# A change to a kernel

A Trainium2 kernel in raw Bass for eight cores. Each change is traced through the code before it is run; then its result is given, and at the end why.

## The inputs

From the reference program:

~~~python
kernel_name = 'mk_prb_d1_jaxref_1024_12a12c'
~~~

The reference program's inputs, by name, type and shape, before any split over the cores:

~~~text
L0_attn_x: float32 [8, 2048, 1024]
L0_attn_Wq: float32 [1024, 1024]
L0_attn_Wk: float32 [1024, 1024]
L0_attn_Wv: float32 [1024, 1024]
L0_attn_Wproj: float32 [1024, 1024]
L0_attn_lq1: float32 [64]
L0_attn_lk1: float32 [64]
L0_attn_lq2: float32 [64]
L0_attn_lk2: float32 [64]
L0_ffn_gate_w: float32 [8, 1024]
L0_ffn_lb_bias: float32 [8]
L0_ffn_expert_gate_w: float32 [8, 512, 1024]
L0_ffn_expert_up_w: float32 [8, 512, 1024]
L0_ffn_expert_down_w: float32 [8, 1024, 512]
L0_ffn_shared_gate_w: float32 [1024, 1024]
L0_ffn_shared_up_w: float32 [1024, 1024]
L0_ffn_shared_down_w: float32 [1024, 1024]
~~~

## The kernel

This version passes the check below. Parts that the changes do not touch are left out, as marked.

~~~python
import math
import numpy as np
import concourse.bass as bass
import concourse.mybir as mybir
from concourse.alu_op_type import AluOpType as AL
from concourse.bass_utils import run_bass_kernel_spmd
F32 = mybir.dt.float32
BF16 = mybir.dt.bfloat16
I32 = mybir.dt.int32
U32 = mybir.dt.uint32
AF = mybir.ActivationFunctionType
AX = mybir.AxisListType.X
C = 1024
T = 2048
NT = 16
HD = 64
E = 8
NQ = 56
NTILE = 39
# ... lines 20 to 23 left out
SB_LO = 16512
SB_HI = 229368
class Lane:
    def __init__(self, sem):
        self.sem = sem
        self.n = 0
# ... lines 30 to 35 stand in the diff
                continue
# ... lines 37 to 42 stand in the diff
        if not sig:
            self.q.append(fn)
            return None
        self.n += 1
        sem = self.sem
# ... lines 48 to 53 stand in the diff
class Ring:
    def __init__(self, nc, name, depth):
        self.sems = [nc.alloc_semaphore(f"{name}{i}") for i in range(depth)]
        self.cnt = [0] * depth
        self.i = 0
    def _slot(self, lane):
        k = self.i % len(self.sems)
        self.i += 1
        if self.cnt[k]:
            lane.need([(self.sems[k], 16 * self.cnt[k])])
        self.cnt[k] += 1
        return self.sems[k], 16 * self.cnt[k]
    def go(self, lane, out, in_, *toks, **kw):
        lane.need(toks)
        sem, v = self._slot(lane)
        lane.q.append(lambda e: e.dma_start(out, in_, **kw).then_inc(sem, 16))
        return sem, v
    def fn(self, lane, f, *toks):
        lane.need(toks)
        sem, v = self._slot(lane)
        lane.q.append(lambda e: f(e).then_inc(sem, 16))
        return sem, v
    def all(self):
        return [(s, 16 * n) for s, n in zip(self.sems, self.cnt) if n]
class Space:
    def __init__(self, nc, name, lo, hi):
        self.nc, self.name, self.at, self.hi = nc, name, lo, hi
    def take(self, name, shape, dt=F32):
        n = int(np.prod(shape[1:])) * (2 if dt == BF16 else 4)
        t = self.nc.alloc_sbuf_tensor_at(f"{name}", list(shape), dt, offset=self.at).ap()
        self.at += (n + 31) // 32 * 32
        assert self.at <= self.hi, (self.name, name, self.at, self.hi)
        return t
def fl(ap):
    return int(np.prod([s for s in ap.shape[1:]]))
def vw(ap, off, dims, parts=128, p0=0):
    f = fl(ap)
    return bass.AP(ap.tensor, p0 * f + off, [[f, parts]] + dims)
def build_program():
    nc = bass.Bass("TRN2", target_bir_lowering=False)
    def din(name, shape):
        return nc.dram_tensor(name, shape, F32, kind="ExternalInput").ap()
    def dint(name, shape, dt):
        return nc.dram_tensor(name, shape, dt, kind="Internal").ap()
    xloc = din("xloc", [T, C])
    xrem = din("xrem", [NQ, 128, 2048])
    wqkv = din("wqkv", [6, 4, 128, 1024])
# ... lines 101 to 107 left out
    cosd = din("cosd", [128, 16 * HD])
    sind = din("sind", [128, 16 * HD])
# ... lines 110 to 118 left out
    PE = Lane(nc.alloc_semaphore("sPE"))
    V = Lane(nc.alloc_semaphore("sV"))
    S = Lane(nc.alloc_semaphore("sS"))
    G = Lane(nc.alloc_semaphore("sG"))
    SP = Lane(None)
    rings = []
    def ring(name, depth):
        rr = Ring(nc, name, depth)
        rings.append(rr)
        return rr
    psum = nc.alloc_psum_tensor("psum", [128, 8, 512], F32).ap()
    bk = [psum[:, i, :] for i in range(8)]
    psb = psum.bitcast(BF16)
    def bank16(i):
        return psb[:, i, :].rearrange("p (a b) -> p a b", b=128)
    def fence():
        toks = [x.tok for x in (PE, V, S, G)]
        for rr in rings:
            toks += rr.all()
        return toks
    def mm(o, lhsT, rhs, start, stop, *toks, sig=False, skip=False):
        return PE.do(lambda e: e.matmul(o, lhsT, rhs, start=start, stop=stop,
                                        skip_group_check=skip), *toks, sig=sig)
# ... lines 142 to 144 left out
    def tt(lane, o, a, b, op, *toks):
        return lane.do(lambda e: e.tensor_tensor(o, a, b, op), *toks)
    def ts(lane, o, a, s1, s2, op0, op1, *toks):
        if op1 is None:
            return lane.do(lambda e: e.tensor_scalar(o, a, s1, None, op0), *toks)
        return lane.do(lambda e: e.tensor_scalar(o, a, s1, s2, op0, op1), *toks)
    def stt(lane, o, a, s, b, op0, op1, *toks):
        return lane.do(lambda e: e.scalar_tensor_tensor(o, a, s, b, op0, op1), *toks)
    def vcp(o, a, *toks):
        return V.do(lambda e: e.tensor_copy(o, a), *toks)
    def gcp(o, a, *toks):
        return G.do(lambda e: e.tensor_copy(o, a), *toks)
    def scp(o, a, *toks):
        return S.do(lambda e: e.copy(o, a), *toks)
    def act(o, a, func, *toks, **kw):
        return S.do(lambda e: e.activation(o, a, func, **kw), *toks)
    def vsum(o, a, *toks):
        return V.do(lambda e: e.reduce_sum(o, a, axis=AX), *toks)
    def vmax(o, a, *toks):
        return V.do(lambda e: e.tensor_reduce(o, a, AX, AL.max), *toks)
    P = Space(nc, "P", SB_LO, SB_LO + 7 * 1024)
    idb = P.take("idb", [128, 128], BF16)
    ub = P.take("ub", [128, 128], BF16)
    mskb = P.take("mskb", [128, 128], BF16)
    onesb = P.take("onesb", [128, 128], BF16)
    ones32 = P.take("ones32", [128, 128])
    gst = P.take("gst", [128, 8, 17], BF16)
    gw32 = P.take("gw32", [128, 8, 8])
    cpool = P.take("cpool", [128, 4])
    lamneg = P.take("lamneg", [128, 1])
    cs8 = P.take("cs8", [128, 8])
    lb8 = P.take("lb8", [128, 8])
    r8 = P.take("r8", [128, 8])
    wm = P.take("wm", [128, 8])
# ... lines 179 to 185 stand in the diff
    for k, val in enumerate(CONST):
        nc.const_aps.register(F32, val, cpool[:, k:k + 1])
    lo1 = SB_LO + 7 * 1024
    B = Space(nc, "B", lo1, SB_HI)
    wld = [B.take(f"wld{i}", [128, 1024]) for i in range(3)]
    st10 = B.take("st10", [128, 112, 10])
    lo2 = B.at
    xnT = B.take("xnT", [128, 2, 8, T], BF16)
    lo3 = B.at
    wldR = ring("wl", 3)
    wld_free = [None] * 3
    wld_i = [0]
    def wload(src, *toks):
        k = wld_i[0] % 3
        wld_i[0] += 1
# ... lines 201 to 208 stand in the diff
        wld_free[k] = (a, b)
        return a, b
    A = Space(nc, "A1", lo3, SB_HI)
    xr = [A.take(f"xr{i}", [128, C]) for i in range(3)]
# ... lines 213 to 220 stand in the diff
    sqb = A.take("sqb", [128, 512])
    t1b = A.take("t1b", [128, 512])
    t2b = A.take("t2b", [128, 512])
    qrow = [A.take(f"qrow{i}", [128, 2, 512], BF16) for i in range(4)]
    stag = [A.take(f"stag{i}", [128, 4, 2, 256], BF16) for i in range(2)]
# ... lines 226 to 230 left out
    wmn = A.take("wmn", [128, 8])
# ... lines 232 to 236 left out
    cR = ring("c", 6)
    ldx = cR.go(SP, gw32.rearrange("p a b -> p (a b)"), gwd[:, :])
    ldl = cR.go(SP, lb8[:, :], lbd[:, :])
    ldq = cR.go(SP, lq4, lqkd[:, :])
    g0 = G.do(lambda e: e.iota(io_f, [[1, 128]], channel_multiplier=0,
                               allow_small_or_imprecise_dtypes=True))
    g1 = G.do(lambda e: e.iota(io_p, [[0, 128]], channel_multiplier=1,
                               allow_small_or_imprecise_dtypes=True))
    g2 = G.do(lambda e: e.iota(r8[:, :], [[1, 8]], channel_multiplier=0,
                               allow_small_or_imprecise_dtypes=True))
    for k, val in enumerate(CONST):
        V.do(lambda e, k=k, val=val: e.memset(cpool[:, k:k + 1], val))
    V.do(lambda e: e.memset(onesb[:, :], 1.0))
    V.do(lambda e: e.memset(ones32[:, :], 1.0))
    t_id = tt(V, idb[:, :], io_f, io_p, AL.is_equal, g0, g1)
    tt(V, ub[:, :], io_p, io_f, AL.is_lt)
    tk = tt(V, mskb[:, :], io_p, io_f, AL.is_gt)
    ts(V, mskb[:, :], mskb[:, :], -30000.0, None, AL.mult, None, tk)
    ts(V, r8[:, :], r8[:, :], -1.0, 8.0, AL.mult, AL.add, g2)
    tg = vcp(gst[:, :, 0:8], gw32[:, :, :], ldx)
# ... lines 257 to 265 stand in the diff
    xrow_free = [None] * 2
    xT_tok = [None] * NT
    lnT_free = [None, None]
    gl_tok = [None, None]
    ld_x = {}
    def ln_load(t):
# ... lines 272 to 277 stand in the diff
                                                b[:, i * 512:i * 512 + 512]), ld_x[t])
# ... lines 279 to 287 stand in the diff
    def ln_b(t):
        k = t % 2
        hi, lo = ln_hl[t]
        dst = xsR.go(SP, XN[t * 128:t * 128 + 128, :],
                     xrow[k].rearrange("p a b -> p (a b)"), hi, lo)
        for hl in range(2):
            for cci in range(8):
                tk = trp(bank16(3 + hl)[:, cci, :], xrow[k][:, hl, cci * 128:cci * 128 + 128],
                         hi, lo, t_id, lnT_free[hl], sig=cci == 7)
            o = xnT[:, hl, :, t * 128:t * 128 + 128]
            lnT_free[hl] = scp(o, bank16(3 + hl), tk)
        xrow_free[k] = (tk, dst)
        xT_tok[t] = tuple(lnT_free)
    def gate_mm(t):
        n = 0
        gb = bk[7 - t % 2]
        for cci in range(8):
            for hl, g in ((0, 0), (0, 8), (1, 0)):
                tk = mm(gb[:, 0:8], xnT[:, hl, cci, t * 128:t * 128 + 128],
                        gst[:, cci, g:g + 8], n == 0, n == 23, *xT_tok[t], t_set,
                        gl_tok[t % 2], sig=n == 23)
                n += 1
        gl_tok[t % 2] = vcp(lgl[:, t, :], gb[:, 0:8], tk)
    def setup_b():
        tk = tt(V, lsc[:, 0:64], lq4[:, 0:64], lq4[:, 64:128], AL.mult, ldq)
        tk = tt(V, lsc[:, 64:128], lq4[:, 128:192], lq4[:, 192:256], AL.mult)
        tk = vsum(ri8[:, 0, 0:2], lsc.rearrange("p (a b) -> p a b", a=2), tk)
        tk = act(ri8[:, 0, 2:4], ri8[:, 0, 0:2], AF.Exp, tk)
        tk = tt(V, ri8[:, 0, 4:5], ri8[:, 0, 2:3], ri8[:, 0, 3:4], AL.subtract, tk)
        tk = ts(V, lamneg[:, :], ri8[:, 0, 4:5], -1.0, -LAMBDA_INIT, AL.mult, AL.add, tk)
        t_s2 = tk
        for cci in range(8):
            tk = mm(bk[6][:, 0:17], onesb[:, :], gst[:, cci, :], cci == 0, cci == 7,
# ... lines 321 to 345 stand in the diff
        a = vcp(st10[:, 2 * n:2 * n + 2, 0:8], b2[:, :, 0:8], tk)
        vcp(st10[:, 2 * n:2 * n + 2, 8:10], b2[:, :, 16:18])
        rq[n, "st"] = tt(V, st10[:, 2 * n:2 * n + 2, 0:8], st10[:, 2 * n:2 * n + 2, 0:8],
                         b2[:, :, 8:16], AL.add, a)
    rq_at = [0]
    def rq_step():
        n = rq_at[0]
        if n < NQ:
# ... lines 354 to 373 stand in the diff
    vR = ring("v", 2)
    qR = ring("q", 2)
    vrow_free = [None] * 2
    qrow_free = [None] * 4
    stag_free = [None] * 2
# ... lines 379 to 382 left out
    def qkv_mm(s):
        ch, t = divmod(s, 16)
        o = bk[s % 3]
        n = 0
        for cci in range(8):
            for hl, wl in ((0, 0), (0, 1), (1, 0)):
                tk = mm(o, xnT[:, hl, cci, t * 128:t * 128 + 128], wb[ch % 2][:, wl, cci, :],
                        n == 0, n == 23, *(ev.get(s - 3) or ()), *wb_tok[ch, cci // 2], *xT_tok[t], sig=n == 23)
                n += 1
        if t == 15:
            wb_free[ch % 2] = tk
        return tk
    def v_post(s, pe):
        ch, t = divmod(s, 16)
        k = s % 2
        o4 = bk[s % 3].rearrange("p (a b) -> p a b", b=128)
        hi = scp(vrow[k][:, :, 1, :], o4, pe, vrow_free[k])
        lo = tt(V, vrow[k][:, :, 0, :], o4, vrow[k][:, :, 1, :], AL.subtract, hi, vrow_free[k])
        ev[s] = (hi, lo)
        later.append((s + 1, lambda: v_store(s, k, hi, lo)))
    def v_store(s, k, hi, lo):
        ch, t = divmod(s, 16)
        vrow_free[k] = vR.go(SP, VD[t, :, ch * 4:ch * 4 + 4, :, :], vrow[k][:, :, :, :], hi, lo)
    def qk_post(s, pe):
        ch, t = divmod(s, 16)
# ... lines 408 to 419 left out
        x1 = tt(V, t18, o8, cb, AL.mult, pe, small.get("t1"), *cs_lds)
        tt(V, t28[:, :, 0:32], o8[:, :, 32:64], vw(sins, t * 64, [[0, 8], [1, 32]]), AL.mult)
        x2 = tt(V, t28[:, :, 32:64], o8[:, :, 0:32], vw(sins, t * 64 + 32, [[0, 8], [1, 32]]),
                AL.mult)
        ev[s] = (sq, x2)
        x3 = tt(V, t1b[:, :], t1b[:, :], t2b[:, :], AL.add, x1, x2)
        x3 = tt(V, t18, t18, vw(ri8, k2 * 8, [[1, 8], [0, 64]]), AL.mult, x3, a)
        hi = scp(qrow[k3][:, 0, :], t1b[:, :], x3, qrow_free[k3])
        lo = tt(V, qrow[k3][:, 1, :], t1b[:, :], qrow[k3][:, 0, :], AL.subtract, hi)
        small["t1"] = lo
        later.append((s + 3, lambda: qk_tr(s, k3, hi, lo)))
    def qk_tr(s, k3, hi, lo):
        ch, t = divmod(s, 16)
        kb = s % 2
        tb = bank16(3 + kb)
        for h in range(4):
            for hl in range(2):
                tk = trp(tb[:, h * 2 + hl, :], qrow[k3][:, hl, h * 128:h * 128 + 128], hi, lo,
                         trb_free[kb], sig=h == 3 and hl == 1)
        qrow_free[k3] = tk
        pr = (s // 2) % 2
        c0 = (t % 2) * 128
        trb_free[kb] = scp(stag[pr][:, :, :, c0:c0 + 128].rearrange("p a b c -> p (a b) c"), tb,
                           tk, stag_free[pr])
        if t % 2 == 1:
            dd = QD if ch >= 4 else KD
            h0 = (ch % 2) * 4
            dst = bass.AP(dd.tensor, h0 * 2 * 128 * T + (t - 1) * 128,
# ... lines 448 to 455 stand in the diff
    gu_free = [[], [], []]
    ahead = []
    def wq(src, fin):
        if len(ahead) == 3:
            wpop(2)
        ahead.append((fin, *wload(src)))
    def wpop(keep=0):
        while len(ahead) > keep:
            fin, k, tk = ahead.pop(0)
            fin(k, tk)
    def gu_quant(j, g):
        def fin(k, tk):
# ... lines 468 to 485 stand in the diff
        if ch == 0 and t + 4 < NT:
            ln_load(t + 4)
        if ch + 1 < 6 and t % 4 == 0:
            wnext = wload(wqkv[ch + 1, t // 4])
# ... lines 490 to 497 stand in the diff
            gu_free[0] = gu_free[1] = [*x_free, *vrow_free]
        if s in (84, 86, 88, 90):
# ... lines 500 to 512 stand in the diff
        later[:] = [f for f in later if f[0] > s]
        for _, f in now:
            f()
        if ch < 2:
# ... lines 517 to 523 stand in the diff
    dnw = A2.take("dnw", [128, 2, 8, C], BF16)
    sil = [A2.take(f"sil{i}", [128, 512]) for i in range(2)]
    hh = [A2.take(f"hh{i}", [128, 512]) for i in range(2)]
    A2 = Space(nc, "A2t", SB_HI - 8 * 1024 - 24, SB_HI)
    xsb = [A2.take(f"xsb{i}", [128, 512]) for i in range(3)]
    zer = A2.take("zer", [128, 512], BF16)
    RT = Space(nc, "RT", at_rt, at_rt + 32 * 1024)
# ... lines 531 to 544 left out
    io40 = RT.take("rio40", [128, 40])
    til = RT.take("rtil", [128, 8])
    endt = RT.take("rend", [128, 9])
    big = RT.take("rbig", [128, 40, 8])
    e40 = RT.take("re40", [128, 40])
    m40 = RT.take("rm40", [128, 40])
    n40 = RT.take("rn40", [128, 40])
    rt_done = []
# ... lines 553 to 556 left out
    def routing():
        for lane in (G, V, S):
# ... lines 559 to 611 left out
        for _ in range(8):
# ... lines 613 to 621 left out
        vcp(pre.rearrange("p a b -> p (a b)"), bk[7][:, 128:256], pk)
        tk_ = vcp(tot.rearrange("p a b -> p (a b)"), bk[7][:, 256:384], pk)
        d = V.do(lambda e: e.memset(tp[:, 0, :], 0.0))
        for i in range(16):
            d = tt(V, tp[:, i + 1, :], tp[:, i, :], tot[:, i, :], AL.add, d, tk_)
            if i % 6 == 5:
                yield
        for o, k in ((O1, 0), (O2, 1)):
            a = tt(V, L[:, 0:16, :], o[:, 0:16, :], bc_t(wm, 16), AL.mult, wk, rt_done[-1] if k else None)
            rt_done.append(vsum(c12[:, k, :], L[:, 0:16, :], a))
        yield
        a = tt(V, T1[:, 0:16, :].rearrange("p a b -> p (a b)").rearrange("p (a b) -> p a b", b=16),
               vw(tp, 128, [[1, 8], [0, 16]]), vw(io16, 0, [[0, 8], [1, 16]]), AL.is_gt, d, g0)
        a = vsum(til[:, :], T1[:, 0:16, :].rearrange("p a b -> p (a b)").rearrange(
            "p (a b) -> p a b", b=16), a)
        d = V.do(lambda e: e.memset(endt[:, 0:1], 0.0))
        for i in range(8):
            d = tt(V, endt[:, i + 1:i + 2], endt[:, i:i + 1], til[:, i:i + 1], AL.add, d, a)
        yield
        a = ts(V, til[:, :], endt[:, 0:8], 128.0, None, AL.mult, None, d)
        x = tt(V, pre[:, :, :], pre[:, :, :], tp[:, 0:16, :], AL.add)
        x = tt(V, pre[:, :, :], pre[:, :, :], bc_t(til, 16), AL.add, x, a)
        for o, k in ((O1, 0), (O2, 1)):
            a = tt(V, T1[:, 0:16, :], o[:, 0:16, :], pre[:, :, :], AL.mult, x, V.tok)
            a = vsum(q4[:, k * 16:k * 16 + 16], T1[:, 0:16, :], a)
            rt_done.append(vcp(slot[:, k, :], q4[:, k * 16:k * 16 + 16], a))
        yield
        a = tt(V, big[:, :, :], vw(endt, 1, [[0, 40], [1, 8]]), vw(io40, 0, [[1, 40], [0, 8]]),
               AL.is_le, d, gi)
        a = vsum(e40[:, :], big[:, :, :], a)
# ... lines 652 to 665 stand in the diff
    dn_tok = {}
    dn_i = [0]
    def dn_quant():
        i = dn_i[0]
        dn_i[0] += 1
        def fin(k, tk):
            dn_tok[i] = wsplit(k, tk, dnw[:, 0, i, :], dnw[:, 1, i, :], *rt_done)
        wq(wsdn[i], fin)
    zR = ring("z", 2)
    z_i = [0]
    def zero():
        j = z_i[0]
        if j < NTILE:
            z_i[0] += 1
            zR.go(SP, XG[j * 128:j * 128 + 128, :].rearrange("p (a b) -> p a b", b=512),
                  vw(zer, 0, [[0, 4], [1, 512]]), tz[0])
    hT_tok = {}
    gu_last = [None]
    hT_free = [rq[NQ - 1, "pe"]]
# ... lines 685 to 688 left out
    gu_free[2] = [y for x in xrow_free for y in x]
    def gu_step(hf, ic, bl, n):
        j = hf * 8 + ic
        k = n % 2
        c0 = hf * 1024 + bl * 512
# ... lines 694 to 708 left out
        sl = slice(bl * 512, bl * 512 + 512)
        hi = scp(hT[:, ic, 0, sl], hh[k][:, :], b, *hT_free)
        lo = tt(V, hT[:, ic, 1, sl], hh[k][:, :], hT[:, ic, 0, sl], AL.subtract, hi)
# ... lines 712 to 719 left out
    def dn_load(n):
        hf, r = divmod(n, 16)
        co, tl = divmod(r, 8)
# ... lines 723 to 727 left out
        toks = [x for ic in range(8) for bl in range(2) for x in hT_tok[hf, ic, bl]]
# ... lines 729 to 747 left out
    for i in range(2):
        gub.append(nc.alloc_sbuf_tensor_at(f"gub{i}", [128, 8, 2, 1024], BF16,
                                           offset=M0 + i * 48 * 1024).ap())
        dnb.append(nc.alloc_sbuf_tensor_at(f"dnb{i}", [128, 4, 2, 1024], BF16,
                                           offset=M0 + i * 48 * 1024 + 32 * 1024).ap())
# ... lines 753 to 761 left out
    for b, A in enumerate((H0, A3)):
# ... lines 763 to 775 left out
    def head_load(h):
# ... lines 777 to 779 left out
        def go(o, src, *toks):
            return lambda: hd_tok[h].append(hdR.go(SP, o, src, *(hd_free[b] or ()), *toks))
# ... lines 782 to 808 left out
    for hf in range(2):
# ... lines 810 to 849 left out
        for r in range(16):
            co, tl = divmod(r, 8)
            pend = later[:]
            later.clear()
            dn_step(hf, co, tl, hf * 16 + r)
# ... lines 855 to 872 left out
        later.clear()
    while z_i[0] < NTILE:
        zero()
    pe_dn = PE.tok
# ... lines 877 to 884 stand in the diff
    wx_i = [6]
    def expert_piece():
        x, i = divmod(wx_i[0], 6)
        k = wx_i[0] % 2
        wx_i[0] += 1
        if x < E:
            ld = wxR.go(G, wx[:, k, :].rearrange("p (a b) -> p a b", b=1024),
                        bass.AP(wexp.tensor, (x * 12 + 2 * i) * 128 * 1024,
                                [[1024, 128], [128 * 1024, 2], [1, 1024]]), wx_free[k])
            wx_tok.append((x, i, k, ld))
        if len(wx_tok) > 1 or x == E:
            expert_split()
    wx_tok = []
# ... lines 898 to 905 stand in the diff
        b = tt(G, to[:, :, 1, :], src, to[:, :, 0, :], AL.subtract, a)
        wx_free[k] = b
        if i in (3, 5):
            sem = (rd_gu if i == 3 else rd_dn)[x]
            G.need([b])
            G.q.append(lambda e: e.sem_inc(sem, 1))
    A = A3
# ... lines 913 to 921 left out
    A = Space(nc, "A3t", SB_HI - 8 * 1024 - 24, SB_HI)
    xsc = [A.take(f"xsc{i}", [128, 2048], BF16) for i in range(2)]
    f3 = fence()
    G.need(x0_tok)
    G.q.append(lambda e: e.sem_inc(rd_gu[0], 1))
    G.q.append(lambda e: e.sem_inc(rd_dn[0], 1))
    SP.need([pe_dn])
    head_clear(1, pe_dn)
    hd_free[1] = [pe_dn]
    scR = ring("sc", 2)
    sgR = ring("sg", 4)
# ... lines 933 to 938 left out
    def scatter(t):
        k = t % 2
        ld = sc_ld[t]
# ... lines 942 to 961 left out
    def a_s(i):
# ... lines 963 to 965 left out
        c0 = 0 if len(parts) == 2 else parts[0][2]
        for c in range(2):
            for pi, (kt, q0, col, n) in enumerate(parts):
                o = psum[:, b0 + c, col:col + n]
                ks = slice(kt * 128, kt * 128 + 128)
                qsl = slice(qb * 512 + q0, qb * 512 + q0 + n)
                dg = kt >= 4 * qb
                end = c == 1 and pi == len(parts) - 1
# ... lines 974 to 984 left out
    def a_p(i):
        k = i % 3
        parts = items[i][3]
        c0 = 0 if len(parts) == 2 else parts[0][2]
# ... lines 989 to 992 left out
        lo = tt(V, pl[k][:, :, c0:512], p32[k][:, :, c0:512], ph[k][:, :, c0:512], AL.subtract,
                h0, h1)
        p_tok[i] = (h1, lo)
    def a_av(i):
# ... lines 997 to 1001 left out
        for kt, q0, col, n in parts:
            for sub in range(q0 // 128, 4):
                for c in range(2):
# ... lines 1005 to 1008 left out
                    sl = slice(s0, s0 + 128)
                    st = x == 0 and a % 3 == 0
                    end = kt == 4 * qb + sub if sub in (0, 3) else kt == 4 * qb + 1
# ... lines 1012 to 1024 left out
    ep = {}
    def epilogue(i, h, qb, pe):
# ... lines 1027 to 1033 left out
        c0 = scp(ac[:, 0:3, 0:129], av3(4, 3), early, *fr)
# ... lines 1035 to 1038 left out
    def ep_a(i, h, qb, n, k, cs):
        ac, oo = acs[k], oob[k]
        f = 8 * 130
        s0, s1 = vw(ac, 128, [[260, 4]]), vw(ac, 258, [[260, 4]])
# ... lines 1043 to 1067 left out
    def ep_c2(i, h, qb, n, k, r_, hi):
        oo = oob[k]
        for j in range(4):
            sl = slice(j * 128, j * 128 + 128)
            lo = stt(V, obf[k][:, 1, sl], oo[:, j, :], ars[k][:, j:j + 1], obf[k][:, 0, sl],
# ... lines 1073 to 1078 left out
        for hl in range(2):
# ... lines 1080 to 1092 left out
    yb = [C1.take(f"yb{i}", [128, C]) for i in range(2)]
# ... lines 1094 to 1097 left out
    hTm = [C1.take(f"hTm{i}", [128, 2, 4, 128], BF16) for i in range(2)]
    wpb = C1.take("wpb", [128, 8, 2, C], BF16)
    wpl = [C1.take(f"wpl{i}", [128, C]) for i in range(2)]
    oT = [C1.take("oT0", [128, 8, 2, 256], BF16)]
    xgR = ring("xg", 2)
    yR = ring("y", 2)
    gm, dm = {}, {}
    xg_ld = {}
    xgr_free = [None] * 2
    xg_tok = {}
    xt_free = [None, None]
# ... lines 1109 to 1111 left out
    def xg_tr(j):
        k = j % 2
        for hl in range(2):
            for cci in range(8):
                tk = trp(bank16(4 + hl)[:, cci, :], xgr[k][:, hl, cci * 128:cci * 128 + 128],
                         xg_ld[j], xt_free[hl], sig=cci == 7)
            if hl == 0:
                xt_free[0] = scp(xgT[k][:, 0, :, :], bank16(4), tk, gm.get(j - 2))
            else:
                xt_free[1] = vcp(xgT[k][:, 1, :, :], bank16(5), tk, gm.get(j - 2))
        xgr_free[k] = tk
        xg_tok[j] = tuple(xt_free)
    def xg_first():
        m = max(x[0] for x in ep if x[1] == "cp")
        for hl in range(2):
# ... lines 1127 to 1130 left out
        xgr_free[0] = tk
# ... lines 1132 to 1137 left out
    SP.need(f3)
    for i in range(NI):
# ... lines 1140 to 1151 left out
        for _, f in now:
# ... lines 1153 to 1156 left out
            scatter(i // 12)
        if i == NI - 24:
            SP.need(sgR.all())
            xg_load(0)
            xg_load(1)
# ... lines 1162 to 1188 stand in the diff
    def m_gu(j):
# ... lines 1190 to 1195 stand in the diff
            for cci in range(8):
                for hl, wl in ((0, 0), (0, 1), (1, 0)):
                    for g in range(2):
                        x = e.matmul(bk[g], xgT[k][:, hl, cci, :],
                                     gub[p][:, cci, wl, g * 512:g * 512 + 512],
                                     start=cci == 0 and hl == 0 and wl == 0,
                                     stop=cci == 7 and hl == 1)
            x.then_inc(sem, 1)
        pe_either(j, body)
# ... lines 1205 to 1210 stand in the diff
        a = act(msl[:, :], bk[0], AF.Silu, tk, mo.get("ms"))
        b = tt(V, mh[:, :], msl[:, :], bk[1], AL.mult, a, tk, mo.get("mh"))
        gt_free[0], gt_free[1] = a, b
        mo["ms"] = b
        hi = scp(hro[k][:, 0, :], mh[:, :], b, mo.get((j - 2, "ht")))
        lo = tt(V, hro[k][:, 1, :], mh[:, :], hro[k][:, 0, :], AL.subtract, hi)
        mo["mh"] = lo
        mo[j, "hl"] = (hi, lo)
# ... lines 1219 to 1237 stand in the diff
            for ic in range(4):
                for hl, wl in ((0, 0), (0, 1), (1, 0)):
                    for co in range(2):
                        x = e.matmul(bk[2 + co], hTm[k][:, hl, ic, :],
                                     dnb[p][:, ic, wl, co * 512:co * 512 + 512],
                                     start=ic == 0 and hl == 0 and wl == 0,
                                     stop=ic == 3 and hl == 1)
            x.then_inc(sem, 1)
        pe_either(j, body)
# ... lines 1247 to 1258 stand in the diff
        later.pop(0)[1]()
    od_all = odR.all()
    f4 = fence()
    G.need(f4)
    while wx_i[0] <= 6 * E:
        expert_piece()
    wpR = ring("wp", 2)
    wpl_free = [None, None]
    wp_all = []
    oTR = ring("ot", 2)
    oT_tok = {}
    oT_free = [None, None]
    def o_load(t):
        kk = (t // 2) % 2
        oT_tok[t // 2] = oTR.go(SP, oT[kk].rearrange("p a b c -> p (a b) c"), bass.AP(
# ... lines 1274 to 1281 stand in the diff
        if j == NTILE - 6:
# ... lines 1283 to 1321 stand in the diff
        for i in range(2):
            tks.append(gyR.fn(G, lambda e, i=i: e.indirect_dma_start(
                out=gy[k][i][:, :], out_offset=None, in_=YD[:, :],
                in_offset=bass.IndirectOffsetOnAxis(ap=slot[:, i, t:t + 1], axis=0)), gy_free[k]))
        gy_tok[t] = tks
    def f_mm(t):
        kk = (t // 2) % 2
        k = t % 2
        c0 = (t % 2) * 128
        tks = []
        for co in range(2):
# ... lines 1333 to 1339 stand in the diff
            tks.append(tk)
        oT_free[kk] = tk
        a = stt(V, fx[k][:, :], gy[k][0][:, :], c12[:, 0, t:t + 1], fx[k][:, :], AL.mult, AL.add,
                *gy_tok[t], fx_tok[t])
        a = stt(V, fx[k][:, :], gy[k][1][:, :], c12[:, 1, t:t + 1], fx[k][:, :], AL.mult, AL.add, a)
# ... lines 1345 to 1351 stand in the diff
        fx_free[t % 2] = ouR.go(SP, out[t * 128:t * 128 + 128, :], fx[t % 2][:, :], b)
    f_load(0)
    f_load(1)
    for t in range(NT):
# ... lines 1356 to 1359 left out
        if t + 2 < NT:
            f_load(t + 2)
    for rr in rings:
        SP.need(rr.all())
    with nc.Block("main") as blk:
        blk.tensor(PE.run)
        blk.vector(V.run)
        blk.scalar(S.run)
        blk.gpsimd(G.run)
        blk.sync(SP.run)
    return nc
_CACHE = {}
def _tile(a):
    return a.reshape(-1, 128, a.shape[1])
def _prep_inputs(inputs):
# ... lines 1375 to 1377 left out
    ch = []
    for name in ("Wv", "Wk", "Wq"):
        wt = f[f"L0_attn_{name}"].T
        for co in range(2):
# ... lines 1382 to 1431 left out
~~~

## The check

Each version is built for the chip and then run in the instruction-level simulator with its race detector on. The run must end, and the outputs must be finite and agree with the reference within bounds. A version can fail by a data race, a semaphore race, a deadlock, NaN or inf, wrong values, a read of memory that it has not written, or a refusal by the build. The simulator fills memory that was never written with NaN and refuses most reads of bytes that still belong to an earlier tile.

## Change 1, to the kernel above

~~~diff
--- before.py
+++ after.py
@@ -30,6 +30,7 @@
         self.q = []
         self.seen = {}
         self.tok = None
+        self.waits = set()
     def need(self, toks):
         for tk in toks:
             if tk is None:
@@ -37,6 +38,7 @@
             h, v = tk
             if self.seen.get(id(h), 0) < v:
                 self.seen[id(h)] = v
+                self.waits.add(len(self.q))
                 self.q.append(lambda e, h=h, v=v: e.wait_ge(h, v))
     def do(self, fn, *toks, sig=True):
         self.need(toks)
@@ -48,6 +50,24 @@
         self.q.append(lambda e: fn(e).then_inc(sem, 1))
         self.tok = (sem, self.n)
         return self.tok
+    def unless(self, reg, val, q0, n0):
+        part = list(enumerate(self.q))[q0:]
+        self.q = self.q[:q0]
+        kept = [fn for i, fn in part if i in self.waits]
+        self.waits = {i for i in self.waits if i < q0}
+        n1 = self.n
+        def f(e):
+            with e.If_eq(reg(), val):
+                for fn in kept:
+                    fn(e)
+                if n1 > n0:
+                    if n0:
+                        e.wait_ge(self.sem, n0)
+                    e.sem_inc(self.sem, n1 - n0)
+            with e.Else():
+                for _, fn in part:
+                    fn(e)
+        self.q.append(f)
     def run(self, e):
         for fn in self.q:
             fn(e)
@@ -179,7 +199,6 @@
     lgl = P.take("lgl", [128, 16, 8])
     c12 = P.take("c12", [128, 2, 16])
     slot = P.take("slot", [128, 2, 16], U32)
-    tabE = P.take("tabE", [128, 40], I32)
     tabN = P.take("tabN", [128, 40], I32)
     tab2 = P.take("tab2", [128, 40], I32)
     CONST = [LN_EPS, RMS_EPS, 64.0 * RMS_EPS, LOG_OML]
@@ -201,8 +220,12 @@
         tk = wldR.go(SP, wld[k][:, :], src, *(wld_free[k] or ()), *toks)
         return k, tk
     def wsplit(k, tk, hi, lo, *toks):
-        a = scp(hi, wld[k].rearrange("p (a b) -> p a b", b=hi.shape[-1])
-                if len(hi.shape) == 3 else wld[k][:, :], tk, *toks)
+        a = wsplit_hi(k, tk, hi, *toks)
+        return wsplit_lo(k, tk, hi, lo, a, *toks)
+    def wsplit_hi(k, tk, hi, *toks):
+        return scp(hi, wld[k].rearrange("p (a b) -> p a b", b=hi.shape[-1])
+                   if len(hi.shape) == 3 else wld[k][:, :], tk, *toks)
+    def wsplit_lo(k, tk, hi, lo, a, *toks):
         src = (wld[k].rearrange("p (a b) -> p a b", b=hi.shape[-1])
                if len(hi.shape) == 3 else wld[k][:, :])
         b = tt(V, lo, src, hi, AL.subtract, a, tk, *toks)
@@ -213,8 +236,8 @@
     vrow = [A.take(f"vrow{i}", [128, 4, 2, 128], BF16) for i in range(2)]
     at_xrow = A.at
     xrow = [A.take(f"xrow{i}", [128, 2, C], BF16) for i in range(2)]
-    xqb = [A.take(f"xqb{i}", [128, 8, 256], BF16) for i in range(4)]
-    xqs = [A.take(f"xqs{i}", [128, 8, 256], BF16) for i in range(4)]
+    xqb = [A.take(f"xqb{i}", [128, 8, 256], BF16) for i in range(5)]
+    xqs = [A.take(f"xqs{i}", [128, 8, 256], BF16) for i in range(3)]
     wb = [A.take(f"wb{i}", [128, 2, 8, 512], BF16) for i in range(2)]
     coss = A.take("coss", [128, 16, HD])
     sins = A.take("sins", [128, 16, HD])
@@ -257,9 +280,11 @@
     tt(V, gst[:, :, 8:16], gw32[:, :, :], gst[:, :, 0:8], AL.subtract, tg)
     V.do(lambda e: e.memset(gst[:, :, 16:17], 1.0))
     t_set = V.tok
-    cR.go(SP, coss.rearrange("p a b -> p (a b)"), cosd[:, :])
-    cs_ld = cR.go(SP, sins.rearrange("p a b -> p (a b)"), sind[:, :])
-    cs_lds = cR.all()
+    cs_lds = []
+    def cs_load():
+        cR.go(SP, coss.rearrange("p a b -> p (a b)"), cosd[:, :])
+        cR.go(SP, sins.rearrange("p a b -> p (a b)"), sind[:, :])
+        cs_lds.extend(cR.all())
     xrR = ring("xr", 3)
     xsR = ring("xs", 2)
     x_free = [None] * 3
@@ -272,6 +297,11 @@
         ld_x[t] = xrR.go(SP, xr[t % 3][:, :], xloc[t * 128:t * 128 + 128, :], x_free[t % 3])
     ln_hl = {}
     def ln_a(t):
+        ln_a1(t)
+        ln_a2(t)
+        ln_a3(t)
+    ln_sc = {}
+    def ln_a1(t):
         b, k = xr[t % 3], t % 2
         for i in range(2):
             tk = V.do(lambda e, i=i: e.bn_stats(lnst[:, k, i * 6:i * 6 + 6],
@@ -279,9 +309,15 @@
         tk = V.do(lambda e: e.bn_aggr(lnmv[:, k, :], lnst[:, k, :]), tk)
         s1 = act(lnr[:, k, 0:1], lnmv[:, k, 1:2], AF.Ln, tk, t_set, bias=LN_EPS)
         s1 = act(lnr[:, k, 0:1], lnr[:, k, 0:1], AF.Exp, s1, scale=-0.5)
+        ln_sc[t] = (s1, tk)
+    def ln_a2(t):
+        b, k = xr[t % 3], t % 2
         xn = ts(V, b[:, :], b[:, :], lnmv[:, k, 0:1], lnr[:, k, 0:1],
-                AL.subtract, AL.mult, s1, tk)
-        hi = scp(xrow[k][:, 0, :], b[:, :], xn, *(xrow_free[k] or ()))
+                AL.subtract, AL.mult, *ln_sc[t])
+        ln_hl[t] = scp(xrow[k][:, 0, :], b[:, :], xn, *(xrow_free[k] or ()))
+    def ln_a3(t):
+        b, k = xr[t % 3], t % 2
+        hi = ln_hl[t]
         lo = tt(V, xrow[k][:, 1, :], b[:, :], xrow[k][:, 0, :], AL.subtract, hi)
         x_free[t % 3] = lo
         ln_hl[t] = (hi, lo)
@@ -321,25 +357,26 @@
                     t_s2, gl_tok[1], sig=cci == 7)
         tk = vcp(ri8[:, 1, :], bk[6][:, 0:8], tk)
         gl_tok[1] = tt(V, cs8[:, :], ri8[:, 1, :], bk[6][:, 8:16], AL.add, tk)
-    xqR = ring("xq", 4)
+    xqR = ring("xq", 5)
     rq = {}
     def rq_load(n):
-        rq[n, "ld"] = xqR.go(G, xqb[n % 4].rearrange("p a b -> p (a b)"), xrem[n],
-                             rq.get((n - 4, "pe")), rq.get((n - 4, "cv")))
+        first = xT_tok[11] if n == 0 else ()
+        rq[n, "ld"] = xqR.go(G, xqb[n % 5].rearrange("p a b -> p (a b)"), xrem[n],
+                             rq.get((n - 5, "pe")), rq.get((n - 5, "cv")), *first)
     def rq_conv(n):
-        rq[n, "cv"] = act(xqs[n % 4][:, :, :], xqb[n % 4][:, :, :], AF.Square, rq[n, "ld"],
-                          rq.get((n - 4, "pe")))
+        rq[n, "cv"] = act(xqs[n % 3][:, :, :], xqb[n % 5][:, :, :], AF.Square, rq[n, "ld"],
+                          rq.get((n - 3, "pe")))
     def rq_mm(n):
-        k = n % 4
+        kb, ks = n % 5, n % 3
         bb = bk[5 + n % 2]
         for i in range(2):
             for cci in range(8):
-                mm(bb[:, i * 32:i * 32 + 17], xqb[k][:, cci, i * 128:i * 128 + 128],
+                mm(bb[:, i * 32:i * 32 + 17], xqb[kb][:, cci, i * 128:i * 128 + 128],
                    gst[:, cci, :], cci == 0, cci == 7, rq[n, "ld"], rq[n, "cv"], rq.get((n - 2, "st")),
                    *gl_tok)
             for cci in range(8):
                 tk = mm(bb[:, i * 32 + 17:i * 32 + 18],
-                        xqs[k][:, cci, i * 128:i * 128 + 128], onesb[:, 0:1],
+                        xqs[ks][:, cci, i * 128:i * 128 + 128], onesb[:, 0:1],
                         cci == 0, cci == 7, sig=cci == 7)
         rq[n, "pe"] = tk
         b2 = bb[:, 0:64].rearrange("p (a b) -> p a b", b=32)
@@ -354,20 +391,22 @@
             rq_load(n)
         if 0 <= n - 2 < NQ:
             rq_conv(n - 2)
-        if 0 <= n - 3 < NQ:
-            rq_mm(n - 3)
+        if 0 <= n - 4 < NQ:
+            rq_mm(n - 4)
         rq_at[0] += 1
     wb_tok = {}
     wb_free = [None, None]
     def w_quant(ch, i):
         w_split(ch, i, *wload(wqkv[ch, i]))
+    def w_center(k, tk):
+        x3 = wld[k].rearrange("p (a b) -> p a b", b=128)
+        a = vsum(wmn[:, :], x3, tk, V.tok)
+        a = ts(V, wmn[:, :], wmn[:, :], -1.0 / 128.0, None, AL.mult, None, a)
+        return tt(V, x3, x3, vw(wmn, 0, [[1, 8], [0, 128]]), AL.add, a)
     def w_split(ch, i, k, tk):
         o = wb[ch % 2]
         if ch < 2:
-            x3 = wld[k].rearrange("p (a b) -> p a b", b=128)
-            a = vsum(wmn[:, :], x3, tk, V.tok)
-            a = ts(V, wmn[:, :], wmn[:, :], -1.0 / 128.0, None, AL.mult, None, a)
-            tk = tt(V, x3, x3, vw(wmn, 0, [[1, 8], [0, 128]]), AL.add, a)
+            tk = w_center(k, tk)
         wb_tok[ch, i] = wsplit(k, tk, o[:, 0, 2 * i:2 * i + 2, :], o[:, 1, 2 * i:2 * i + 2, :],
                                wb_free[ch % 2])
     ev = {}
@@ -448,8 +487,6 @@
                           [[T, 128], [128 * T, 8], [1, 256]])
             tok = trb_free[kb]
             stag_free[pr] = qR.go(SP, dst, stag[pr].rearrange("p a b c -> p (a b) c"), tok)
-    ln_load(0)
-    ln_load(1)
     A2 = Space(nc, "A2", lo3, SB_HI)
     guw = [A2.take(f"guw{i}", [128, 2, 2, 8, 128], BF16) for i in range(3)]
     gu_tok = {}
@@ -468,18 +505,41 @@
             b = guw[j % 3]
             gu_tok[j, g] = wsplit(k, tk, b[:, 0, g, :, :], b[:, 1, g, :, :], *gu_free[j % 3])
         wq(wsgu[j % 8, g], fin)
-    wq0 = [wload(wqkv[0, i]) for i in range(2)]
+    w0, c0 = {}, {}
+    def w0_hi(i):
+        w0[i, "hi"] = wsplit_hi(w0[i][0], c0[i], wb[0][:, 0, 2 * i:2 * i + 2, :])
+    def w0_lo(i):
+        wb_tok[0, i] = wsplit_lo(w0[i][0], c0[i], wb[0][:, 0, 2 * i:2 * i + 2, :],
+                                 wb[0][:, 1, 2 * i:2 * i + 2, :], w0[i, "hi"])
+    ln_load(0)
+    w0[0] = wload(wqkv[0, 0])
+    w0[1] = wload(wqkv[0, 1])
+    ln_load(1)
+    w0[2] = wload(wqkv[0, 2])
     ln_load(2)
-    ln_a(0)
+    ln_a1(0)
+    c0[0] = w_center(*w0[0])
+    ln_a2(0)
+    w0_hi(0)
+    c0[1] = w_center(*w0[1])
+    w0_hi(1)
+    ln_a3(0)
     ln_b(0)
-    w_split(0, 0, *wq0[0])
-    w_split(0, 1, *wq0[1])
-    w_quant(0, 2)
-    ln_a(1)
-    ln_b(1)
+    w0_lo(0)
+    w0[3] = wload(wqkv[0, 3])
+    w0_lo(1)
+    c0[2] = w_center(*w0[2])
+    ln_a1(1)
+    w0_hi(2)
+    ln_a2(1)
+    w0_lo(2)
     ln_load(3)
-    w_quant(0, 3)
+    c0[3] = w_center(*w0[3])
+    ln_a3(1)
+    w0_hi(3)
+    w0_lo(3)
     ln_a(2)
+    gate_mm(0)
     due = 0.0
     for s in range(96):
         ch, t = divmod(s, 16)
@@ -490,8 +550,8 @@
         if ch + 1 < 6 and t % 4 == 2:
             w_split(ch + 1, t // 4, *wnext)
         if s >= 16:
-            due += 59.0 / 78.0
-            while due >= 1.0 and rq_at[0] < NQ + 3:
+            due += 60.0 / 78.0
+            while due >= 1.0 and rq_at[0] < NQ + 4:
                 due -= 1.0
                 rq_step()
         if s == 84:
@@ -500,13 +560,18 @@
             gu_quant((s - 84) // 4, (s - 84) // 2 % 2)
         if s in (86, 88, 90, 92):
             wpop()
-        if ch == 0 and t + 3 < NT:
+        if ch == 0 and 3 < t + 3 < NT:
             ln_a(t + 3)
         pe = qkv_mm(s)
         if ch == 0:
+            if t == 0:
+                ln_b(1)
+                ln_a(3)
+                cs_load()
+            else:
+                gate_mm(t)
             if t + 2 < NT:
                 ln_b(t + 2)
-            gate_mm(t)
         if s == 4:
             setup_b()
         now = [f for f in later if f[0] <= s]
@@ -517,7 +582,7 @@
             v_post(s, pe)
         else:
             qk_post(s, pe)
-    while rq_at[0] < NQ + 3:
+    while rq_at[0] < NQ + 4:
         rq_step()
     hT = A2.take("hT", [128, 8, 2, 1024], BF16)
     at_rt = A2.at
@@ -652,14 +717,16 @@
         a = ts(V, e40[:, :], e40[:, :], 7.0, None, AL.min, None, a)
         x = V.do(lambda e: e.memset(n40[:, :], 1.0))
         x = tt(V, n40[:, 1:40], e40[:, 1:40], e40[:, 0:39], AL.not_equal, a, x)
-        rt_done.append(vcp(tabE[:, :], e40[:, :], a))
+        x = ts(V, n40[:, :], n40[:, :], -8.0, 8.0, AL.mult, AL.add, x)
+        x = tt(V, n40[:, :], n40[:, :], e40[:, :], AL.max, x)
         rt_done.append(vcp(tabN[:, :], n40[:, :], x))
         yield
-        x = a
-        a = vcp(m40[:, :], e40[:, :], x)
+        a = vcp(m40[:, :], e40[:, :], a)
         for st in range(2, 8, 2):
             y = ts(V, n40[:, :], e40[:, :], float(st), -2.0, AL.is_ge, AL.mult, V.tok)
             a = tt(V, m40[:, :], m40[:, :], n40[:, :], AL.add, a, y)
+        y = ts(V, n40[:, :], io40[:, :], endt[:, 8:9], 2.0, AL.is_ge, AL.mult, V.tok, a)
+        a = tt(V, m40[:, :], m40[:, :], n40[:, :], AL.max, a, y)
         rt_done.append(vcp(tab2[:, :], m40[:, :], a))
         yield
     rt = routing()
@@ -877,8 +944,8 @@
     z_tok = zR.all()
     rd_gu = [nc.alloc_semaphore(f"lg{i}") for i in range(E)]
     rd_dn = [nc.alloc_semaphore(f"ln{i}") for i in range(E)]
-    end_gu = [nc.alloc_semaphore(f"eg{i}") for i in range(E)]
-    end_dn = [nc.alloc_semaphore(f"en{i}") for i in range(E)]
+    end_gu = nc.alloc_semaphore("egu")
+    end_dn = nc.alloc_semaphore("edn")
     wx = nc.alloc_sbuf_tensor_at("wx", [128, 2, 2048], F32, offset=M0 + 96 * 1024).ap()
     wxR = ring("wx", 2)
     wx_free = [None, None]
@@ -898,8 +965,8 @@
     def expert_split():
         x, i, k, ld = wx_tok.pop(0)
         if i in (0, 4) and x >= 2:
-            end = (end_gu if i == 0 else end_dn)[x - 2]
-            G.q.append(lambda e: e.wait_ge(end, 1))
+            end = end_gu if i == 0 else end_dn
+            G.q.append(lambda e: e.wait_ge(end, 2 ** (x - 1)))
         to = gub[x % 2][:, 2 * i:2 * i + 2] if i < 4 else dnb[x % 2][:, 2 * i - 8:2 * i - 6]
         src = wx[:, k, :].rearrange("p (a b) -> p a b", b=1024)
         a = gcp(to[:, :, 0, :], src, ld)
@@ -1162,27 +1229,41 @@
         if i == NI - 8:
             xg_first()
     assert not hjobs
+    regs = []
+    for lane, m in ((PE, 6), (V, 1), (S, 1)):
+        rl = []
+        regs.append(rl)
+        lane.q.append(lambda e, rl=rl, m=m: rl.extend(e.alloc_register(f"rg{i}") for i in range(m)))
+    r_pe, r_v, r_s = regs
+    def pe_regs(j):
+        PE.q.append(lambda e: e.reg_load(r_pe[2 * (j % 3)], tabN[0:1, j:j + 1]))
+        PE.q.append(lambda e: e.reg_load(r_pe[2 * (j % 3) + 1], tab2[0:1, j:j + 1]))
     def pe_expert(j, end, ld):
+        def leaf(e, lo, hi):
+            if hi - lo == 1:
+                e.sem_inc(end, 2 ** lo)
+                e.wait_ge(ld[lo], 1)
+                return
+            mid = (lo + hi) // 2
+            with e.If_lt(r_pe[2 * (j % 3)], mid):
+                leaf(e, lo, mid)
+            with e.Else():
+                leaf(e, mid, hi)
         def f(e):
-            e.reg_load(reg[0], tabN[0:1, j:j + 1])
-            e.reg_load(reg[1], tabE[0:1, j:j + 1])
-            with e.If_eq(reg[0], 1):
-                for x in range(E):
-                    with e.If_eq(reg[1], x):
-                        for y in range(x):
-                            e.sem_inc(end[y], 1)
-                        e.wait_ge(ld[x], 1)
+            with e.If_lt(r_pe[2 * (j % 3)], E):
+                leaf(e, 0, E)
         PE.q.append(f)
-    reg = []
-    PE.q.append(lambda e: reg.extend(e.alloc_register(f"rg{i}") for i in range(3)))
     def pe_either(j, body):
         def f(e):
-            e.reg_load(reg[2], tab2[0:1, j:j + 1])
-            with e.If_eq(reg[2], 1):
+            with e.If_eq(r_pe[2 * (j % 3) + 1], 1):
                 body(e, 1)
             with e.Else():
                 body(e, 0)
         PE.q.append(f)
+    MAYBE = 2 * T // 128
+    def pe_unless(j, q0, n0):
+        if j >= MAYBE:
+            PE.unless(lambda: r_pe[2 * (j % 3) + 1], 2, q0, n0)
     gt_free = [ex_tok[NI - 1], ex_tok[NI - 2]]
     xt_free[:] = [acc_free[0], acc_free[1]]
     mo = {"htf": acc_free[2]}
@@ -1190,6 +1271,7 @@
         k = j % 2
         PE.need([gm.get(j - 1)])
         pe_expert(j, end_gu, rd_gu)
+        q0, n0 = len(PE.q), PE.n
         PE.need([*xg_tok[j], *gt_free])
         sem = PE.sem
         def body(e, p):
@@ -1205,6 +1287,7 @@
         PE.n += 1
         tk = PE.tok = (sem, PE.n)
         gm[j] = tk
+        pe_unless(j, q0, n0)
     def m_post(j):
         k = j % 2
         tk = gm[j]
@@ -1219,19 +1302,24 @@
     def m_ht(j):
         k = j % 2
         tb = bank16(6)
+        q0, n0 = len(PE.q), PE.n
         for hl in range(2):
             for ic in range(4):
                 tk = trp(tb[:, hl * 4 + ic, :], hro[k][:, hl, ic * 128:ic * 128 + 128],
                          *mo[j, "hl"], mo.get("htf"), sig=hl == 1 and ic == 3)
+        pe_unless(j, q0, n0)
         mo[j, "ht"] = tk
-        mo["htf"] = mo[j, "hc"] = scp(hTm[k].rearrange("p a b c -> p (a b c)"), psb[:, 6, :], tk,
-                                      dm.get(j - 2))
+    def m_hc(j):
+        k = j % 2
+        mo["htf"] = mo[j, "hc"] = scp(hTm[k].rearrange("p a b c -> p (a b c)"), psb[:, 6, :],
+                                      mo[j, "ht"], dm.get(j - 2))
     db2 = [ex_tok[NI - 1], ex_tok[NI - 2]]
     yb_free = [None, None]
     def m_dn(j):
         k = j % 2
         PE.need([dm.get(j - 1)])
         pe_expert(j, end_dn, rd_dn)
+        q0, n0 = len(PE.q), PE.n
         PE.need([mo[j, "hc"], *db2])
         sem = PE.sem
         def body(e, p):
@@ -1247,12 +1335,29 @@
         PE.n += 1
         tk = PE.tok = (sem, PE.n)
         dm[j] = tk
-        a = scp(yb[k][:, 0:512], bk[2], tk, yb_free[k])
-        b = vcp(yb[k][:, 512:1024], bk[3], tk, yb_free[k])
+        pe_unless(j, q0, n0)
+    def m_y(j):
+        k = j % 2
+        a = scp(yb[k][:, 0:512], bk[2], dm[j], yb_free[k])
+        b = vcp(yb[k][:, 512:1024], bk[3], dm[j], yb_free[k])
         db2[0], db2[1] = a, b
         mo[j, "y"] = (a, b)
+    def maybe(j, f):
+        if j < MAYBE:
+            f(j)
+            return
+        at = []
+        for lane, r in ((S, r_s), (V, r_v)):
+            lane.q.append(lambda e, r=r: e.reg_load(r[0], tab2[0:1, j:j + 1]))
+            at.append((lane, r, len(lane.q), lane.n))
+        f(j)
+        for lane, r, q0, n0 in at:
+            if len(lane.q) > q0:
+                lane.unless(lambda r=r: r[0], 2, q0, n0)
     def y_store(j):
         yb_free[j % 2] = yR.go(SP, YD[j * 128:j * 128 + 128, :], yb[j % 2][:, :], *mo[j, "y"])
+    pe_regs(0)
+    xg_tr(1)
     m_gu(0)
     while later:
         later.sort(key=lambda z: z[0])
@@ -1274,8 +1379,12 @@
             OD.tensor, t * 128, [[T, 128], [128 * T, 16], [1, 256]]), oT_free[kk])
     for j in range(NTILE):
         if j:
+            if j + 1 < NTILE:
+                xg_tr(j + 1)
+            m_ht(j - 1)
             m_gu(j)
-        m_post(j)
+            maybe(j - 1, m_hc)
+        maybe(j, m_post)
         if j == 2:
             for lane in (V, S, SP):
                 lane.need(f4)
@@ -1283,39 +1392,44 @@
             SP.need(od_all)
             o_load(0)
         if j + 1 < NTILE:
-            xg_tr(j + 1)
-        if j >= 1:
-            m_dn(j - 1)
-        m_ht(j)
+            pe_regs(j + 1)
         if j + 2 < NTILE:
             xg_load(j + 2)
         if j >= 1:
+            m_dn(j - 1)
+            maybe(j - 1, m_y)
             y_store(j - 1)
+        if j == NTILE - 2:
+            oT.append(nc.alloc_sbuf_tensor_at("oT1", [128, 8, 2, 256], BF16, offset=lo1).ap())
+            SP.need(xgr_free)
+            o_load(2)
         if 8 <= j < 16:
             i = j - 8
             ld = wpR.go(SP, wpl[i % 2][:, :], wprj[i], wpl_free[i % 2])
             a = scp(wpb[:, i, 0, :], wpl[i % 2][:, :], ld)
             wp_all.append(tt(V, wpb[:, i, 1, :], wpl[i % 2][:, :], wpb[:, i, 0, :], AL.subtract, a))
             wpl_free[i % 2] = wp_all[-1]
+    m_ht(NTILE - 1)
+    maybe(NTILE - 1, m_hc)
     m_dn(NTILE - 1)
+    maybe(NTILE - 1, m_y)
     y_store(NTILE - 1)
     A = Space(nc, "A5", M0, M0 + 96 * 1024)
-    oT.append(A.take("oT1", [128, 8, 2, 256], BF16))
     gy = [[A.take(f"gy{i}{k}", [128, C]) for k in range(2)] for i in range(2)]
     fx = [A.take(f"fx{i}", [128, C]) for i in range(2)]
-    f5 = fence()
-    for lane in (V, S, SP, G):
-        lane.need(f5)
+    SP.need([PE.tok])
+    G.need([PE.tok, *yR.all()])
     gyR = ring("gy", 4)
     fxR = ring("fx", 2)
     ouR = ring("ou", 2)
     gy_tok, fx_tok = {}, {}
     gy_free = [None, None]
     fx_free = [None, None]
-    pb_free = [*gt_free, *db2]
+    pb_free = [mo["htf"], ep[31, "cp"], *xt_free]
+    p_bank = [6, 7, 4, 5]
     def f_load(t):
         k = t % 2
-        if t % 2 == 0 and t:
+        if t % 2 == 0 and t >= 4:
             o_load(t)
         fx_tok[t] = fxR.go(SP, fx[k][:, :], SH[t * 128:t * 128 + 128, :], fx_free[k])
         tks = []
@@ -1333,7 +1447,7 @@
             m = 0
             for h in range(8):
                 for hl, wl in ((0, 0), (0, 1), (1, 0)):
-                    tk = mm(bk[2 * k + co], oT[kk][:, h, hl, c0:c0 + 128],
+                    tk = mm(bk[p_bank[2 * k + co]], oT[kk][:, h, hl, c0:c0 + 128],
                             wpb[:, h, wl, co * 512:co * 512 + 512], m == 0, m == 23,
                             oT_tok[t // 2], pb_free[2 * k + co], *wp_all, sig=m == 23)
                     m += 1
@@ -1345,7 +1459,7 @@
         gy_free[k] = a
         for co in range(2):
             sl = slice(co * 512, co * 512 + 512)
-            pb_free[2 * k + co] = b = tt(V, fx[k][:, sl], fx[k][:, sl], bk[2 * k + co], AL.add, a,
+            pb_free[2 * k + co] = b = tt(V, fx[k][:, sl], fx[k][:, sl], bk[p_bank[2 * k + co]], AL.add, a,
                                          tks[co])
         later.append(lambda: f_store(t, b))
     def f_store(t, b):
~~~

### Trace

1. Hunks, in order.
- Lane gains `waits`; `need` records wait positions; new `unless` wraps part of a queue in If/Else.
- `tabE` is dropped. `wsplit` is cut into `wsplit_hi` and `wsplit_lo`.
- `xqb` goes 4 to 5 buffers and `xqs` 4 to 3, with ring `xq` at 5.
- The cos/sin loads move into `cs_load`. `ln_a` is cut in three.
- The rq pipeline lags by 4 steps. `w_center` is split out and the prologue is reordered.
- The tables change: `tabN` holds an expert or 8, `tab2` holds parity or 2.
- `end_gu` and `end_dn` become one semaphore each, raised by powers of two.
- Registers are loaded on PE, V and S. `pe_unless` and `maybe` skip unused tiles.
- The MoE loop is reordered. `oT1` moves to `lo1`, and the tail uses banks 6, 7, 4, 5 with narrower fences.

2. Prologue. Does a load overwrite a `wld` slot still in use? `w0[0..2]` take slots 0, 1, 2. `w0[3]` takes slot 0 and is written after `w0_lo(0)`, which sets `wld_free[0] = (a, b)`. `w_center` rewrites `wmn` behind `V.tok`, so the former read is finished. `ln_load(3)` reuses `xr[0]`, and `ln_a3(0)` has already set `x_free[0]`. `ln_load(4)` at s=0 reuses `xr[1]` after `ln_a3(1)`. These hold.

3. Row order. `ln_a(2)` writes `xrow[0]` under `xrow_free[0]` from `ln_b(0)`. At s=0, `ln_b(1)` precedes `ln_a(3)`, so `xrow_free[1]` exists. Then `ln_b(2)` runs. At s=1, `ln_a(4)` finds `xrow_free[0]` set by that `ln_b(2)`. `gate_mm(0)` needs `xT_tok[0]`, which is set. Cos/sin are first used at s=32, long after `cs_lds.extend` at s=0. The `c` ring has used five of six slots.

4. rq. At step m the order is load m, conv m-2, mm m-4. Load m needs "pe" of m-5, issued at step m-1. Conv m-2 writes `xqs[(m-2)%3]` and needs "pe" of m-5, also at step m-1. The drain goes to NQ+4, so mm reaches n=55. Total `xqb`+`xqs` stays at eight buffers, so no growth.

5. Tables. `n40[0]` is 1 by memset, then 1*-8+8 = 0, and max with e40[0] gives the expert. A change gives the expert; an unchanged tile gives 8. For `tab2`, parity is 0 or 1; `is_ge endt[8]` times 2, then max, gives 2 for a tile at or past the total. Each step after the memset of `n40` carries a token or `V.tok`, and `n40` is overwritten only behind a token later than the `tabN` copy. `MAYBE` = 4096/128 = 32, and 4096 assignments fill at least 32 tiles, so lower tiles are never skipped.

6. End semaphores. Does `wait_ge(end, 2 ** (x - 1))` pass too early? Entering experts 0..x-2 sums to at most 2^(x-1)-1; entering x-1 or above reaches it. For x=2 the threshold is 2, met by expert 1. The maximum sum is 255. `PE.need([gm.get(j - 1)])` stands before the increment, so the matmuls on the older buffer are complete. This is sound.

7. `unless` on PE. In the skipping branch the kept waits run, then `e.wait_ge(self.sem, n0)`, then `sem_inc(self.sem, n1 - n0)`. The wait on n0 keeps the raise behind earlier completions. For `m_gu` the waits are on `xg_tok` and `gt_free`, both from earlier work. For `m_ht` the waits are on `hl` and `htf`, also already issued. PE cannot block itself here.

8. `maybe` on S and V. The waits kept are all those of the region, run before the single raise. Is there a region in which S and V feed each other? `m_hc` uses S only. `m_y` has S and V both waiting on `dm[j]` from PE, with no exchange. `m_post` is different:
- `a = act(msl[:, :], bk[0], AF.Silu, tk, mo.get("ms"))` on S;
- `b = tt(V, mh..., AL.mult, a, tk, ...)` on V, waiting for S;
- `hi = scp(hro[k][:, 0, :], mh[:, :], b, ...)` on S, waiting for V;
- `lo = tt(V, hro[k][:, 1, :], ..., hi)` on V, waiting for S.

9. Numbers for a skipped tile. Let S stand at s and V at v before `m_post(j)`. Then a = s+1, b = v+1, hi = s+2, lo = v+2. S's region holds the PE wait, the act, wait V>=v+1, the copy. V's region holds wait S>=s+1 (and any PE wait), the mult, wait S>=s+2, the subtract. In the skipping branch, S runs wait PE, wait V>=v+1, and only then `sem_inc(S, 2)`. V runs wait S>=s+1, wait S>=s+2, and only then `sem_inc(V, 2)`. V is at v until S raises; S is at s until V raises. Neither can move.

10. Could the wait be absent? `need` omits one only if `seen` already covers it. The value v+1 is created inside this region by `tt(V...)`, so S cannot have seen it; likewise s+1 for V. `self.waits.add(len(self.q))` marks the index just before the append, and `enumerate(self.q)` counts from 0, so the waits are truly kept. Could another lane raise S or V? Only `do` and `unless` of the lane itself do so in the printed lines. The cycle stands.

11. Is the branch taken? It needs `tab2` = 2 for some j in 32..38, that is, a total below 39. The total is the sum of eight ceilings of count/128 over 4096 assignments. Thirty-nine needs padding of 7*128 = 896 out of a possible 1016, so nearly every expert must just overflow a tile. With ordinary routing the total is about 36, so j=36, 37 and 38 skip. With j<32 the Else-free path runs, so the hang comes late.

12. Remaining places. `oT1` takes 8*2*256*2 = 8192 bytes at `lo1`, where `wld` held 12288; what else sits there in this phase is in lines left out, though `SP.need(xgr_free)` points at `xgr`. `G.need([PE.tok, *yR.all()])` covers the expert buffers and YD. Banks 6, 7, 4, 5 carry `htf`, `ep[31,"cp"]` and `xt_free`; the copy behind the second is not printed. For a skipped tile `y_store` would write stale, finite rows that nobody gathers.

13. Weighing. Prologue, rq, tables and end semaphores close. The exchange inside `m_post` under `maybe` is circular once waits are hoisted before one combined raise, and it occurs on every schedule for any skipped tile. The build sees only If/Else branches, so the stop is expected in the simulator. The forecast is a deadlock between the scalar and vector engines at the first unused tile.

Verdict before the run: it deadlocks (chance of passing: 5 in 100).

### Result

The version deadlocked.

~~~text
DeadlockException: Deadlock detected!
simulate(): machine quiescent with 5 timeline(s) still parked — deadlock:
  Core 0: ACT waits for DVE, DVE waits for ACT.
  The program has branches, so an instruction said to be still to come may never run.
  Core 0: ACT is stuck at I-39062 (EventSemaphore, just after kernel.py:1351): sV (Sem101) is 2209 and must be >= 2210. DVE I-34828 (EventSemaphore) would add 2, but comes 5 instructions after I-34823, where DVE is stuck; 81 more instructions would add to it.
  Core 0: DVE is stuck at I-34823 (EventSemaphore, just after kernel.py:1351): sS (Sem102) is 1814 and must be >= 1815. ACT I-39064 (EventSemaphore, just before kernel.py:180) would add 2, but comes 2 instructions after I-39062, where ACT is stuck; 23 more instructions would add to it.
  Core 0: SP is stuck at I-41417 (EventSemaphore, just before kernel.py:89): sS (Sem102) is 1814 and must be >= 1817. ACT I-39064 (EventSemaphore, just before kernel.py:180) would add 2, but comes 2 instructions after I-39062, where ACT is stuck; 23 more instructions would add to it.
  Core 0: PL is stuck at I-39869 (EventSemaphore, just after kernel.py:166): sPE (Sem100) is 1277 and must be >= 1285. PE I-28195 (EventSemaphore) would add 1, but comes 3 instructions after I-28192, where PE is stuck; 52 more instructions would add to it.
  ... the rest is left out
~~~

## Trying a fix

Step 9 found it: ACT at sV 2209 needs 2210, DVE at sS 1814 needs 1815, and each `add 2` in `unless` stands behind the other's wait. The skipping branch must raise each signal at its place among the waits; mending `unless` covers every caller.

~~~diff
--- before.py
+++ after.py
@@ -32,4 +32,5 @@
         self.tok = None
         self.waits = set()
+        self.sigs = set()
     def need(self, toks):
         for tk in toks:
@@ -48,4 +49,5 @@
         self.n += 1
         sem = self.sem
+        self.sigs.add(len(self.q))
         self.q.append(lambda e: fn(e).then_inc(sem, 1))
         self.tok = (sem, self.n)
@@ -54,15 +56,20 @@
         part = list(enumerate(self.q))[q0:]
         self.q = self.q[:q0]
-        kept = [fn for i, fn in part if i in self.waits]
+        kept = [(i in self.waits, fn) for i, fn in part if i in self.waits or i in self.sigs]
         self.waits = {i for i in self.waits if i < q0}
+        self.sigs = {i for i in self.sigs if i < q0}
         n1 = self.n
+        rest = n1 - n0 - sum(not w for w, _ in kept)
         def f(e):
             with e.If_eq(reg(), val):
-                for fn in kept:
-                    fn(e)
-                if n1 > n0:
-                    if n0:
-                        e.wait_ge(self.sem, n0)
-                    e.sem_inc(self.sem, n1 - n0)
+                if n0 and n1 > n0:
+                    e.wait_ge(self.sem, n0)
+                for w, fn in kept:
+                    if w:
+                        fn(e)
+                    else:
+                        e.sem_inc(self.sem, 1)
+                if rest:
+                    e.sem_inc(self.sem, rest)
             with e.Else():
                 for _, fn in part:
~~~

A skipped `m_post` now keeps the order of the full one: S raises 1815, V raises 2210, S raises 1816, V raises 2211. The wait for `n0` comes first, so earlier work of the lane is complete before any raise. `m_gu` and `m_dn` bypass `do`, and `rest` supplies their one count. The remaining risk is the tail that the stop hid, above all `oT1` at `lo1` and the reused banks, which rest partly on lines left out. Chance of passing: 80 in 100.

The patched version passed the check.

The pass confirms that counts raised one by one among the kept waits let a skipped `m_post` finish; the patched version was not run on a chip. It cures the fault and keeps the skipping of unused tiles. In the skipping branch the wait for `n0` moves ahead of the kept waits. The left-out lines about `lo1` and the banks raised no failure here, but no run tested those hunks alone.

## Why change 1 failed

The rule comes from the code: a branch that replaces skipped work must not hold a count back behind a wait that can end, directly or through other engines, only after that count is given. Before the change, `m_post` ran for every tile without a branch, so each instruction's own `then_inc` stood between the waits. A chip would hang too (not run): the Trainium skill's page "Debugging Trainium Hangs" names unsatisfiable semaphore waits as a cause.

The trace in hindsight. The forecast before the run was right, and step 9 decided it, with step 10 showing that the waits are really kept. The figure in step 11 of a total of "about 36", with 36 to 38 skipped, was a guess about routing, and the messages bear it out. From sPE 1277 to the 1285 that PL needs, the printed loop has eight counts left, from `m_ht(36)` to `m_dn(38)`, so ACT and DVE stand in `m_post(36)`. A skipped `m_post` of tiles 32 to 35 would have stopped earlier, so tile 36 was the first unused one on core 0. Step 12 rested on left-out lines for the buffers at `lo1` and for `ep[31,"cp"]`. The patched version passed with those lines unchanged, which favours them in the simulator only.

To carry over. When a branch replaces skipped work by its semaphore effects, the safe form is to wait for the lane's earlier work and then replay waits and increments in their original order. If one combined increment follows all the waits, look for a wait among them that needs, directly or through other engines, one of the counts held back.
